# A change to a kernel

A Trainium2 kernel in raw Bass. Each change is traced through the code before it is run; then its result is given, and at the end why.

## The inputs

From the reference program:

~~~python
kernel_name = 'mk_xattn_ffn_d2_seqx_r4_82f186'
~~~

The reference program's inputs, by name, type and shape:

~~~text
x: float32 [4, 1024, 256]
ctx_1024: float32 [4, 77, 256]
mask_BxS2_ik0: int32 [4, 77]
L0_xattn_W_Q: float32 [256, 256]
L0_xattn_b_Q: float32 [256]
L0_xattn_W_K: float32 [256, 256]
L0_xattn_b_K: float32 [256]
L0_xattn_W_V: float32 [256, 256]
L0_xattn_b_V: float32 [256]
L0_xattn_W_O: float32 [256, 256]
L0_xattn_b_O: float32 [256]
L0_ffn_q_node_w: float32 [15, 256]
L0_ffn_q_node_b: float32 [15]
L0_ffn_q_w1: float32 [16, 256, 64]
L0_ffn_q_b1: float32 [16, 64]
L0_ffn_q_w2: float32 [16, 64, 256]
L0_ffn_q_b2: float32 [16, 256]
L0_ffn_k_node_w: float32 [15, 256]
L0_ffn_k_node_b: float32 [15]
L0_ffn_k_w1: float32 [16, 256, 64]
L0_ffn_k_b1: float32 [16, 64]
L0_ffn_k_w2: float32 [16, 64, 256]
L0_ffn_k_b2: float32 [16, 256]
L0_ffn_v_node_w: float32 [15, 256]
L0_ffn_v_node_b: float32 [15]
L0_ffn_v_w1: float32 [16, 256, 64]
L0_ffn_v_b1: float32 [16, 64]
L0_ffn_v_w2: float32 [16, 64, 256]
L0_ffn_v_b2: float32 [16, 256]
L1_xattn_q_w: float32 [256, 256]
L1_xattn_q_b: float32 [256]
L1_xattn_k_w: float32 [256, 256]
L1_xattn_k_b: float32 [256]
L1_xattn_v_w: float32 [256, 256]
L1_xattn_v_b: float32 [256]
L1_ffn_router_w: float32 [256, 8]
L1_ffn_router_b: float32 [8]
L1_ffn_w_c_fc: float32 [8, 256, 1024]
L1_ffn_b_c_fc: float32 [8, 1, 1024]
L1_ffn_w_gate: float32 [8, 256, 1024]
L1_ffn_b_gate: float32 [8, 1, 1024]
L1_ffn_w_c_proj: float32 [8, 1024, 256]
L1_ffn_b_c_proj: float32 [8, 1, 256]
~~~

## The kernel

This version passes the check below. Parts that the changes do not touch are left out, as marked.

~~~python
import concourse.bass as bass
from concourse import mybir
from contextlib import ExitStack
F32 = mybir.dt.float32
BF16 = mybir.dt.bfloat16
I32 = mybir.dt.int32
U32 = mybir.dt.uint32
ALU = mybir.AluOpType
ACT = mybir.ActivationFunctionType
AX = mybir.AxisListType
P = 128
B, SEQ, D = 4, 1024, 256
NT = B * SEQ // P
TPB = SEQ // P
GT = 4
DC = D // P
HEADS, DK, CTX = 16, 16, 77
HH = HEADS // 2
# ... lines 19 to 28 left out
SET_TILES = NT + LEAVES
SET_ROWS = SET_TILES * P
FS = 8
GB = 2
WS = 4
IT_SET = SET_TILES // FS
W1W = DC * LEAF_W + 2
ZR = 16
# ... lines 37 to 47 stand in the diff
    def __init__(self, eng, sem):
        self.eng, self.sem, self.base, self.n = eng, sem, 0, 0
    def restart(self, base):
        self.base, self.n = base, 0
    def count(self, ins):
        self.n += 1
        ins.then_inc(self.sem, 1)
    def wait(self):
        self.eng.wait_ge(self.sem, self.base + self.n)
# ... lines 57 to 59 left out
def xattn_ffn_kernel(nc, x_in, ctx_in, mask_in, xa, ffn, moe, out):
    es = ExitStack()
    with es:
        def sb(name, shape, dt=F32, scope=es):
            return scope.enter_context(nc.sbuf_tensor(name, shape, dt))
        def pb(name, shape, dt=F32, scope=es):
            return scope.enter_context(nc.psum_tensor(name, shape, dt))
        def sem(name):
            return es.enter_context(nc.semaphore(name))
        x = sb("x", [P, NT, D])
        ident = sb("ident", [P, P])
# ... lines 71 to 73 left out
        nw = sb("nw", [P, 2, NT])
        stat_all = sb("stat_all", [P, NT, 6])
        mean_all = sb("mean_all", [P, NT])
        rstd_all = sb("rstd_all", [P, NT])
# ... lines 78 to 89 left out
        zq = sb("zq", [P, NT, D])
# ... lines 91 to 94 left out
        onehot = sb("onehot", [P, NT, LEAVES3], BF16)
        before = sb("before", [P, NT + 1, LEAVES3], BF16)
# ... lines 97 to 101 left out
        expert_id = sb("expert_id", [P, EXPERTS])
        trash = sb("trash", [P, B, TOPK * TPB])
        scan_on = sb("scan_on", [P, EXPERTS, TOPK * TPB])
        cnt_i = sb("cnt_i", [P, LEAVES3], I32)
        padded, incl, base = (sb(n, [P, LEAVES3]) for n in ("padded", "incl", "base"))
        rowt = sb("rowt", [P, TPB, LEAVES3])
        rowf = sb("rowf", [P, 3, TPB])
        row_i = sb("row_i", [P, 3, NT], U32)
        leaff = sb("leaff", [1, 3, SET_TILES])
        leaf_i = sb("leaf_i", [1, 3 * SET_TILES], I32)
        routerw = sb("routerw", [P, DC, EXPERTS])
        routerb = sb("routerb", [P, EXPERTS])
        logit = sb("logit", [P, NT, EXPERTS])
        best = sb("best", [P, NT, 8])
        best_i = sb("best_i", [P, NT, 8], U32)
        choice = sb("choice", [P, NT, TOPK])
        prob = sb("prob", [P, TOPK, NT])
        ohs = sb("ohs", [P, B, EXPERTS, TOPK * TPB], BF16)
        ohb = sb("ohb", [P, B, EXPERTS, TOPK * TPB], BF16)
        upto = sb("upto", [P, EXPERTS, TOPK * TPB])
        xrow = sb("xrow", [P, TOPK * TPB])
        rankt = sb("rankt", [P, EXPERTS, TOPK * TPB])
        rankf = sb("rankf", [P, TOPK * TPB])
        read_i = sb("read_i", [P, B, TOPK * TPB], U32)
# ... lines 126 to 133 stand in the diff
            ctx_sb = sb("ctx_sb", [CTX, B, D], scope=r1)
            ctxT = sb("ctxT", [P, DC, B * CTX], scope=r1)
            wk = {L: sb(f"wk_{L}", [P, DC, D], scope=r1) for L in "ac"}
            wv = {L: sb(f"wv_{L}", [P, DC, D], scope=r1) for L in "ac"}
            kT = {L: sb(f"kT_{L}", [P, DC, B * CTX], scope=r1) for L in "ac"}
# ... lines 139 to 173 left out
                psum_exp = sb("psum_exp", [P, 4], scope=r3)
        with ExitStack() as r5:
            wc = sb("wc", [P, 2, DC, HID], scope=r5)
            wg = sb("wg", [P, 2, DC, HID], scope=r5)
            wp = sb("wp", [P, 2, HID // P, D], scope=r5)
# ... lines 179 to 192 stand in the diff
        psM = pb("psM", [P, 512])
        s_x0 = sem("x_batch0_loaded")
        s_ctx, s_x, s_w, s_mask = sem("ctx_loaded"), sem("x_loaded"), sem("weights_loaded"), sem("mask_loaded")
        s_ident, s_const, s_hs = sem("ident_ready"), sem("consts_ready"), sem("headsel_ready")
        s_poolc = sem("pool_chain")
        p_ctxT, p_ctxTc, p_k, p_kc, p_v, p_vc = (sem(n) for n in
            ("ctxT_done", "ctxT_copied", "k_done", "k_copied", "v_done", "v_copied"))
        s_kb = {L: sem(f"kb_ready_{L}") for L in "ac"}
        s_neg = sem("neg_ready")
        s_out = sem("out_stored")
        s_dve = sem("dve_chain")
        N_ = {}
        for L in "ac":
            for n in ("yT_done", "yT_copied", "q_done", "q_copied", "scores_done", "shifted", "exp_done",
                      "prT_done", "prT_copied", "pv_done", "o_ready", "oT_done", "oT_copied", "wo_done",
                      "y_ready", "x_biased", "x_updated", "chain"):
                N_[L, n] = sem(f"{L}_{n}")
        for L in "bd":
            for n in ("z_ready", "zT_done", "zT_copied", "node_done", "scores_used", "rank_done", "chain"):
                N_[L, n] = sem(f"{L}_{n}")
        for n in ("zT_done", "zT_copied", "w_copied", "h_done", "h_copied", "y_done", "y_copied"):
            N_["f", n] = sem(f"f_{n}")
        for n in ("tr_done", "tr_copied", "scores_done", "bias_ready", "exp_done", "pT_done", "pT_copied", "pv_done",
                  "x_updated", "chain"):
            N_["g", n] = sem(f"g_{n}")
        s_node, s_zeros, s_zfill, s_tables = sem("node_loaded"), sem("zeros_ready"), sem("zero_filled"), sem("tables_ready")
# ... lines 219 to 226 stand in the diff
        s_yload = [sem(f"outputs_gathered{u}") for u in range(GS)]
        s_rows, s_leaf = sem("rows_ready"), sem("leaf_table_ready")
        s_scat = [sem(f"scattered{s}") for s in range(3)]
        s_qgath, s_kgath, s_vgath = sem("queries_gathered"), sem("keys_gathered"), sem("values_gathered")
        s_leafw = [sem(f"leaf_weights_loaded{s}") for s in range(3)]
        s_zload = [sem(f"tiles_loaded{g}") for g in range(FS // GB)]
        s_ystore = [sem(f"y_stored{g}") for g in range(FS // GB)]
# ... lines 234 to 240 left out
        def prep_loads_act(act):
# ... lines 242 to 248 left out
            act.dma_start(x[:, TPB:NT, :], x_v[:, TPB:NT, :]).then_inc(s_x, 16)
        N_W = 14
        def prep_pool(pool):
            ch = Link(pool, s_poolc)
            ch(nc.gpsimd.memset(ident[:], 0.0))
            nc.gpsimd.affine_select(out=ident[:], in_=ident[:], compare_op=ALU.not_equal, fill=1.0, base=0,
                                    pattern=[[-1, P]], channel_multiplier=1).then_inc(s_ident, 1)
            ch(nc.gpsimd.memset(headsel[:], 1.0 / DK ** 0.5))
            ch(nc.gpsimd.affine_select(out=headsel[:], in_=headsel[:], compare_op=ALU.is_ge, fill=0.0, base=0,
                                       pattern=[[-DK, HH]], channel_multiplier=1))
            nc.gpsimd.affine_select(out=headsel[:], in_=headsel[:], compare_op=ALU.is_ge, fill=0.0, base=DK - 1,
                                    pattern=[[DK, HH]], channel_multiplier=-1).then_inc(s_hs, 1)
# ... lines 261 to 266 left out
        def key_blocks(eng, e, L, copied):
            eng.wait_ge(p_kc, copied)
            for b in range(B):
                for j in range(DC):
                    e.tensor_tensor(
# ... lines 272 to 274 left out
                        op=ALU.mult).then_inc(s_kb[L], 1)
        def prep_pe(pe):
            pe.wait_ge(s_ident, 1)
            pe.wait_ge(s_ctx, 16)
            for b in range(B):
                for c in range(DC):
                    i = nc.tensor.transpose(psS[:, c, 0, b * CTX:(b + 1) * CTX], ctx_sb[:, b, c * P:(c + 1) * P],
                                            ident[0:CTX, 0:CTX])
# ... lines 283 to 291 left out
            for n, (L, b) in enumerate((L, b) for L in "ac" for b in range(B)):
                if n >= 2:
                    pe.wait_ge(p_vc, n - 1)
                for c in range(DC):
                    i = nc.tensor.matmul(psT[0:CTX, n % 2, 0:D], ctxT[:, c, b * CTX:(b + 1) * CTX],
                                         wv[L][:, c, :], start=(c == 0), stop=(c == DC - 1))
                i.then_inc(p_v, 1)
        def prep_act(act):
            for c in range(DC):
                act.wait_ge(p_ctxT, c + 1)
                nc.scalar.copy(ctxT[:, c, :], psS[:, c, 0, 0:B * CTX]).then_inc(p_ctxTc, 1)
# ... lines 303 to 307 left out
        def prep_dve(dve):
            dve.wait_ge(s_mask, 16)
            nc.vector.tensor_scalar(neg[:].rearrange("p b s -> p (b s)"), mask_sb[:], 0, NEG,
                                    ALU.is_gt, ALU.mult).then_inc(s_neg, 1)
            dve.wait_ge(s_w, 16 * N_W)
            for n, (L, b) in enumerate((L, b) for L in "ac" for b in range(B)):
                dve.wait_ge(p_v, n + 1)
                nc.vector.tensor_tensor(
                    out=vb[L][:, b, :, 0:DK],
                    in0=psT[0:CTX, n % 2, 0:D].rearrange("p (h d) -> p h d", h=HEADS),
                    in1=bv_bc[L][:].rearrange("p (h d) -> p h d", h=HEADS), op=ALU.add).then_inc(p_vc, 1)
# ... lines 319 to 358 left out
        def front_act(act, L, G, g2, f):
            if f < GT:
                act.wait_ge(N_[L, "yT_done"], GT * G + f + 1)
                nc.scalar.copy(sa["yT"][:, :, f * P:(f + 1) * P],
                               psM[:, 0:D].rearrange("p (c t) -> p c t", c=DC)).then_inc(N_[L, "yT_copied"], 1)
# ... lines 364 to 368 left out
        def xattn_pe(pe, L):
# ... lines 370 to 435 left out
            else:
                pe.wait_ge(N_["g", "tr_copied"], TPB + 2 * NT)
# ... lines 438 to 489 left out
        def normalise(dst, T, m, r):
            return nc.vector.tensor_scalar(dst, x[:, T, :], m, r, ALU.subtract, ALU.mult)
        def xattn_dve(dve, L):
# ... lines 493 to 499 left out
            def step(b, k, first, last):
                n = STEPS * b + k
                if 3 <= k + (0 if first else 3) and k - 3 < STEPS:
                    par, tp, j = (k - 3) % 2, ((k - 3) // 2) % 2, (k - 3) % 2
                    dve.wait_ge(N_[L, "pv_done"], n - 2)
                    pv = psO[:, 0:HH * VW].rearrange("p (h d) -> p h d", h=HH)
                    ch(nc.vector.reciprocal(sa["rinv"][:, par, :], pv[:, :, DK]))
                    if j == 0 and not (first and k < 7):
                        dve.wait_ge(N_[L, "oT_done" if L == "a" else "x_updated"], TPB * b + (k - 3) // 2 - 1)
                    nc.vector.tensor_tensor(
                        out=sa["o"][:, tp, j * P:(j + 1) * P].rearrange("p (h d) -> p h d", h=HH),
                        in0=pv[:, :, 0:DK], in1=sa["rinv"][:, par, :].unsqueeze(2).broadcast_to([P, HH, DK]),
                        op=ALU.mult).then_inc(N_[L, "o_ready"], 1)
                if L == "a" and k % 2 == 1 and not (first and k < 7):
# ... lines 514 to 516 left out
                    nc.vector.tensor_tensor(out=x[:, T, :], in0=psM[:, 0:D], in1=x[:, T, :], op=ALU.add)\
# ... lines 518 to 543 left out
            else:
                dve.wait_ge(N_["g", "x_updated"], NT)
# ... lines 546 to 553 left out
        def xattn_pool(pool, L):
            if L == "a":
                with pool.Fori(0, NT) as T:
                    pool.wait_ge(N_["a", "y_ready"], T + 1)
                    nc.gpsimd.tensor_tensor(out=x[:, T, :], in0=x[:, T, :], in1=bo_bc[:], op=ALU.add)\
                        .then_inc(N_["a", "x_biased"], 1)
            else:
                with pool.Fori(0, NT // 2) as t2:
                    for u in range(2):
                        pool.wait_ge(N_["c", "o_ready"], 4 * t2 + 2 * u + 2)
                        nc.gpsimd.tensor_tensor(out=x[:, 2 * t2 + u, :], in0=x[:, 2 * t2 + u, :],
                                                in1=sa["o"][:, u, :], op=ALU.add).then_inc(N_["c", "x_updated"], 1)
        def route_sync(sp):
            sp.dma_start(nodew[:], ffn["node_w"].rearrange("(c p) n -> p c n", p=P)).then_inc(s_node, 16)
            sp.dma_start(nodeb[:], ffn["node_b"].partition_broadcast(P)).then_inc(s_node, 16)
            sp.dma_start(routerw[:], moe["router_w"].rearrange("(c p) n -> p c n", p=P)).then_inc(s_node, 16)
            sp.dma_start(routerb[:], moe["router_b"].partition_broadcast(P)).then_inc(s_node, 16)
# ... lines 571 to 581 stand in the diff
            ch(nc.gpsimd.affine_select(out=tri[:], in_=tri[:], compare_op=ALU.is_ge, fill=0.0, base=0,
                                       pattern=[[1, P]], channel_multiplier=-1))
            ch(nc.gpsimd.memset(ones_bf[:], 1.0))
            ch(nc.gpsimd.memset(before[:, 0, :], 0.0))
            ch(nc.gpsimd.memset(ones_row[:], 1.0))
            for s in range(3):
                ch(nc.gpsimd.memset(set_leaf0[:, s, :], float(s % 2 * LEAVES)))
            ch(nc.gpsimd.iota(tile_row[:], pattern=[[P, SET_TILES]], base=0, channel_multiplier=0,
                              allow_small_or_imprecise_dtypes=True))
            ch(nc.gpsimd.memset(scan_on[:], 1.0))
# ... lines 592 to 598 stand in the diff
                m = nc.tensor.transpose(psT[:, k % 2, c * P:(c + 1) * P], zq[:, T, c * P:(c + 1) * P], ident[:])
            m.then_inc(N_[L, "zT_done"], 1)
        def score_bank(b):
            return (psO, psM)[b % 2]
        def route_pe(pe, L, w, width, after):
            def scores(b, k):
# ... lines 605 to 626 left out
        def route_act(act, L):
            def body(b, first):
                for k in range(TPB):
                    T = TPB * b + k
                    act.wait_ge(N_[L, "zT_done"], T + 1)
                    if not (first and k < 2):
                        act.wait_ge(N_[L, "node_done"], T - 1)
                    nc.scalar.copy(zT_of[L][:, k % 2], psT[:, k % 2, 0:D].rearrange("p (c t) -> p c t", c=DC))\
                        .then_inc(N_[L, "zT_copied"], 1)
            body(0, True)
            with act.Fori(1, B) as b:
                body(b, False)
        def route_norm(L, b):
            for T in range(TPB * b, TPB * (b + 1)):
                normalise(zq[:, T, :], T, mean_all[:, T:T + 1], rstd_all[:, T:T + 1]).then_inc(N_[L, "z_ready"], 1)
# ... lines 642 to 648 left out
        def tree_dve(dve):
            ch = Link(dve, N_["b", "chain"])
            dve.wait_ge(s_node, 64)
            dve.wait_ge(s_zfill, N_ZFILL)
            dve.wait_ge(N_["a", "x_updated"], NT)
            dve.wait_ge(s_tables, 1)
            ch(nc.vector.tensor_scalar(nodeb[:], nodeb[:], -1.0, None, ALU.mult))
            def batch(b):
# ... lines 657 to 665 left out
                ch.count(nc.vector.tensor_scalar(p1[:, :, 0], bv[:, :, 0], -1.0, 1.0, ALU.mult, ALU.add))
                ch(nc.vector.tensor_scalar(p1[:, :, 1], bv[:, :, 0], 1.0, None, ALU.mult))
                for l in range(1, DEPTH):
# ... lines 669 to 674 left out
                    ch(nc.vector.tensor_tensor(out=dst[:, :, :, 1], in0=src, in1=bv[:, :, w - 1:2 * w - 1], op=ALU.mult))
# ... lines 676 to 690 left out
            for b in range(B):
# ... lines 692 to 697 left out
                nc.vector.tensor_copy(row_i[:, :, b * TPB:(b + 1) * TPB], rowf[:]).then_inc(s_rows, 1)
# ... lines 699 to 703 left out
            nc.vector.tensor_tensor(out=leaf_i[:].rearrange("p (s t) -> p s t", s=3), in0=leaff[:],
                                    in1=set_leaf0[:], op=ALU.add).then_inc(s_leaf, 1)
        def rank_pe(pe):
            pe.wait_ge(s_before, NT)
# ... lines 708 to 715 left out
        def scatter_pool(pool):
            pool.wait_ge(s_zfill, N_ZFILL)
            pool.wait_ge(N_["b", "z_ready"], NT)
            for s in range(3):
                for T in range(NT):
                    if s == 0 and T % TPB == 0:
                        pool.wait_ge(s_rows, T // TPB + 1)
                    nc.gpsimd.indirect_dma_start(
                        out=sorted_in[s][:, :], out_offset=bass.IndirectOffsetOnAxis(ap=row_i[:, s, T:T + 1], axis=0),
                        in_=zq[:, T, :], in_offset=None).then_inc(s_scat[s], 16)
        def gather(pool, dst, s, T, done):
            nc.gpsimd.indirect_dma_start(
                out=dst, out_offset=None, in_=sorted_out[s][:, :],
                in_offset=bass.IndirectOffsetOnAxis(ap=row_i[:, s, T:T + 1], axis=0)).then_inc(done, 16)
        def gather_pool(pool):
            for s in range(3):
                pool.wait_ge(s_scat[s], 16 * NT)
# ... lines 733 to 770 left out
        def ffn_sync(sp):
            def rows(buf, it, g):
                return buf[bass.ds((it * FS + g * GB) * P, GB * P), :].rearrange("(u p) d -> p u d", p=P)
            def load(s, it, g):
                sp.dma_start(zt[:, g * GB:(g + 1) * GB, :], rows(sorted_in[s], it, g)).then_inc(s_zload[g], 16)
            def store(s, it, g):
                sp.wait_ge(N_["f", "y_copied"], s * SET_TILES + (it * FS + (g + 1) * GB))
                sp.dma_start(rows(sorted_out[s], it, g), yt[:, g * GB:(g + 1) * GB, :]).then_inc(s_ystore[g], 16)
            sp.wait_ge(N_["a", "x_updated"], NT)
# ... lines 780 to 782 left out
            for s in range(3):
                sp.wait_ge(s_leafw[s], 32)
                sp.wait_ge(s_scat[s], 16 * NT)
# ... lines 786 to 942 left out
        def sa_act(act):
            def copy_key(b, k, n):
                act.wait_ge(N_["g", "tr_done"], n)
                nc.scalar.copy(kTs[:, b % 2, :, k * P:(k + 1) * P],
                               psM[:, 0:D].rearrange("p (c t) -> p c t", c=DC)).then_inc(N_["g", "tr_copied"], 1)
# ... lines 948 to 951 left out
            def step(b, k, first, last):
# ... lines 953 to 965 left out
                if k - 1 < TPB and not (first and k < 1):
                    if not (first and k < 3):
                        act.wait_ge(N_["g", "pv_done"], n - 2)
                    for h in range(2):
                        act.wait_ge(N_["g", "pT_done"], 2 * (n - 1) + h + 1)
                        nc.scalar.copy(pgT[:, (k - 1) % 2, 4 * h:4 * h + 4, :],
                                       psT[:, h, :].rearrange("p (q t) -> p q t", q=4)).then_inc(N_["g", "pT_copied"], 1)
# ... lines 973 to 976 left out
        def sa_dve(dve):
            ch = Link(dve, N_["g", "chain"])
            def step(b, k, first, last):
                n = TPB * b + k
                if k < TPB:
                    dve.wait_ge(N_["g", "scores_done"], n + 1)
                    par = k % 2
                    ch(nc.vector.tensor_reduce(smax[:, par:par + 1], psS[:, par].rearrange("p h s -> p (h s)"),
# ... lines 985 to 987 left out
                    nc.vector.tensor_scalar(nmax[:, par:par + 1], smax[:, par:par + 1], -SA_SCALE, None, ALU.mult)\
                        .then_inc(N_["g", "bias_ready"], 1)
                if k - 2 < TPB and not (first and k < 2):
# ... lines 991 to 993 left out
                    nc.vector.scalar_tensor_tensor(x[:, T, :], psO[:, 0:D], rsum[:, k % 2:k % 2 + 1], x[:, T, :],
                                                   ALU.mult, ALU.add).then_inc(N_["g", "x_updated"], 1)
            sa_bodies(dve, step, ch, per=2 * TPB)
        def topk_pe(pe, b):
            pe.wait_ge(s_ohs, b + 1)
            o = psS[:, b // 2, b % 2, 0:EXPERTS * TOPK * TPB]
            nc.tensor.matmul(o, tri[:], ohs[:, b].rearrange("p e q -> p (e q)"), start=True, stop=False)
            nc.tensor.matmul(o, ones_bf[:], ohb[:, b].rearrange("p e q -> p (e q)"), start=False, stop=True)\
                .then_inc(s_xrank, 1)
        def topk_act(act):
            act.wait_ge(s_gap, B)
            nc.scalar.activation(prob[:, 1, :], prob[:, 1, :], ACT.Exp).then_inc(s_gexp, 1)
        def topk_dve(dve):
            ch = Link(dve, N_["d", "chain"])
            dve.wait_ge(N_["c", "x_updated"], NT)
            dve.wait_ge(s_node, 16 * 4)
            def batch(b):
                tiles = slice(TPB * b, TPB * (b + 1))
                dve.wait_ge(N_["d", "node_done"], TPB * (b + 1))
                nc.vector.tensor_tensor(
                    out=logit[:, tiles, :],
                    in0=score_bank(b)[:, 0:TPB * EXPERTS].rearrange("p (t e) -> p t e", t=TPB),
                    in1=routerb[:].unsqueeze(1).broadcast_to([P, TPB, EXPERTS]), op=ALU.add)\
# ... lines 1017 to 1023 left out
                nc.vector.tensor_tensor(out=prob[:, 1, tiles], in0=best[:, tiles, 1], in1=best[:, tiles, 0], op=ALU.subtract)\
                    .then_inc(s_gap, 1)
                ch.wait()
                ch(nc.vector.tensor_copy(choice[:, tiles, :], best_i[:, tiles, 0:TOPK]))
                for k in range(TOPK):
                    ch.count(nc.vector.tensor_tensor(
                        out=ohs[:, b, :, k * TPB:(k + 1) * TPB],
                        in0=choice[:, tiles, k].unsqueeze(1).broadcast_to([P, EXPERTS, TPB]),
                        in1=expert_id[:].unsqueeze(2).broadcast_to([P, EXPERTS, TPB]), op=ALU.is_equal))
                ch.wait()
                ch(nc.vector.tensor_tensor_scan(upto[:].rearrange("p e q -> p (e q)"), scan_on[:].rearrange("p e q -> p (e q)"),
                                                ohs[:, b].rearrange("p e q -> p (e q)"), 0.0, ALU.mult, ALU.add))
# ... lines 1036 to 1042 stand in the diff
                    in1=ohs[:, b], op=ALU.mult))
                ch(nc.vector.tensor_reduce(rankf[:], rankt[:].rearrange("p e q -> p q e"), AX.X, ALU.add))
                ch(nc.vector.scalar_tensor_tensor(xrow[:], rankf[:], float(CAP), xrow[:], ALU.min, ALU.add))
                nc.vector.tensor_copy(read_i[:, b, :], xrow[:]).then_inc(s_rows, 1)
                ch(nc.vector.tensor_scalar(rankf[:], rankf[:], float(CAP), None, ALU.is_le))
                ch(nc.vector.tensor_tensor(out=xrow[:], in0=xrow[:], in1=trash[:, b, :], op=ALU.subtract))
                ch(nc.vector.tensor_tensor(out=xrow[:], in0=xrow[:], in1=rankf[:], op=ALU.mult))
                nc.vector.tensor_tensor(out=write_i[:, b, :], in0=xrow[:], in1=trash[:, b, :], op=ALU.add).then_inc(s_rows, 1)
            route_dve(ch, "d", batch)
            dve.wait_ge(s_gexp, 1)
            ch(nc.vector.tensor_scalar(prob[:, 0, :], prob[:, 1, :], 1.0, None, ALU.add))
            ch(nc.vector.reciprocal(prob[:, 0, :], prob[:, 0, :]))
            ch(nc.vector.tensor_tensor(out=prob[:, 1, :], in0=prob[:, 1, :], in1=prob[:, 0, :], op=ALU.mult))
        def dispatch_pool(pool):
            for b in range(B):
                pool.wait_ge(s_rows, B + 2 * (b + 1))
# ... lines 1059 to 1070 stand in the diff
        def turns(eng, body):
            body(0, True, False)
            with eng.Fori(1, EP - 1) as t:
                body(t, False, False)
            body(EP - 1, False, True)
        def moe_sync(sp):
            def load(e, q):
                sp.dma_start(wc[:, q], moe["w_c"][e].rearrange("(c p) h -> p c h", p=P)).then_inc(s_wload[q], 16)
                sp.dma_start(wg[:, q], moe["w_g"][e].rearrange("(c p) h -> p c h", p=P)).then_inc(s_wload[q], 16)
# ... lines 1080 to 1127 stand in the diff
                for q in range(2):
                    for blk, (c0, w) in enumerate(BLOCKS):
                        pos = q * NB + blk
# ... lines 1131 to 1137 stand in the diff
                                pe.wait_ge(N_["e", "gated"], n - 1)
                            for which, wt in enumerate((wc, wg)):
                                for c in range(DC):
                                    m = nc.tensor.matmul(psS[:, m_ % 2, which, 0:w], wt[:, q, c, m_ * P:(m_ + 1) * P],
                                                         xT[:, par, c, 0:w], start=(c == 0), stop=(c == DC - 1))
                                m.then_inc(N_["e", "hg_done"], 1)
                            if m_ == 1 and not (first and pos == 0):
                                pq, pblk = divmod(pos - 1, NB) if pos else (1, NB - 1)
                                outputs(t if pos else t - 1, pq, pblk, first)
                            if m_ == 4:
                                nq, nblk = divmod(pos + 1, NB)
                                if nq < 2:
                                    transposes(t, nq, nblk, first)
                                elif not last:
                                    transposes(t + 1, 0, 0, False)
                if last:
# ... lines 1154 to 1173 stand in the diff
                        pos = q * NB + blk
                        for m_ in range(HCH):
                            n = (t * 2 * NB + pos) * HCH + m_
                            act.wait_ge(N_["e", "hg_done"], 2 * n + 1)
                            if not (first and pos == 0 and m_ < 2):
                                act.wait_ge(N_["e", "gated"], n - 1)
                            nc.scalar.activation(hb[:, m_ % 2, 0:w], psS[:, m_ % 2, 0, 0:w], ACT.Identity,
                                                 bias=bcg[:, q, m_:m_ + 1]).then_inc(N_["e", "h_ready"], 1)
                            if m_ == 0:
                                if pos or not first:
                                    silu(n - 1, (pos + 1) % 2, HCH - 1, BLOCKS[(pos - 1) % NB][1], first)
                            else:
# ... lines 1186 to 1192 stand in the diff
                                if nq < 2:
                                    copies(t, nq, nblk)
                                elif not last:
                                    copies(t + 1, 0, 0)
                if last:
                    silu(EP * 2 * NB * HCH - 1, 1, HCH - 1, BLOCKS[NB - 1][1], False)
            copies(0, 0, 0)
            turns(act, body)
# ... lines 1201 to 1214 stand in the diff
                    for blk, (c0, w) in enumerate(BLOCKS):
                        pos = q * NB + blk
                        for m_ in range(HCH):
                            n = (t * 2 * NB + pos) * HCH + m_
                            dve.wait_ge(N_["e", "hg_done"], 2 * n + 2)
                            dve.wait_ge(N_["e", "h_ready"], n + 1)
                            if not (first and pos == 0 and m_ < 2):
                                dve.wait_ge(N_["e", "silu_done"], n - 1)
                            nc.vector.scalar_tensor_tensor(hg[:, m_ % 2, 0:w], psS[:, m_ % 2, 1, 0:w],
                                                           bcg[:, q, HCH + m_:HCH + m_ + 1], hb[:, m_ % 2, 0:w],
                                                           ALU.add, ALU.mult).then_inc(N_["e", "gated"], 1)
                            if m_ == 1 and not (first and pos == 0):
                                pq, pblk = divmod(pos - 1, NB) if pos else (1, NB - 1)
# ... lines 1228 to 1261 stand in the diff
                sp.dma_start(out_v[:, bass.ds(g * GS, GS), :], x[:, bass.ds(g * GS, GS), :]).then_inc(s_out, 16)
            sp.wait_ge(s_out, 16 * (NT // GS))
        block = es.enter_context(nc.Block())
        @block.sync
        def _(sp):
# ... lines 1267 to 1304 left out
        def _(pe):
# ... lines 1306 to 1312 left out
            route_pe(pe, "d", routerw, EXPERTS, lambda b: topk_pe(pe, b))
            moe_pe(pe)
def kernel(**inputs):
# ... lines 1316 to 1320 left out
    def dram(name, a=None):
        a = np.ascontiguousarray(inputs[name] if a is None else a)
        arrays[f"in_{name}"] = a
        return nc.dram_tensor(f"in_{name}", a.shape, mybir.dt.from_np(a.dtype), kind="ExternalInput").ap()
# ... lines 1325 to 1362 left out
~~~

## The check

Each version is built for the chip and then run in the instruction-level simulator with its race detector on. The run must end, and the outputs must be finite and agree with the reference within bounds. A version can fail by a data race, a semaphore race, a deadlock, NaN or inf, wrong values, a read of memory that it has not written, or a refusal by the build. The simulator fills memory that was never written with NaN and refuses most reads of bytes that still belong to an earlier tile. The race detector takes semaphore waits and drains, with what follows from them, as order. Queue order serves between TensorE's matmuls and transposes, except in the row-tile case below; on another engine it does not order a compute instruction's write after an earlier compute instruction's read, whatever the distance. It also counts as data races, when nothing orders them, two engines on one PSUM bank and 32-partition quadrant, reads included; two matmuls from different row tiles of one tiling mode into one bank and quadrant; and two Pool instructions in which different Q7 cores both read or both write the same 16 partitions, the cores being counted from each operand's start partition. A wait on an engine's compute instruction covers its earlier compute instructions. Most reads of SBUF or PSUM bytes last written under another tensor's name are refused, padding included.

## Change 1, to the kernel above

~~~diff
--- before.py
+++ after.py
@@ -37,11 +37,15 @@
 SA_SCALE = D ** -0.5
 EXPERTS, TOPK = 8, 2
 CAP = int(1.2 * TOPK * SEQ // EXPERTS)
-SLOTS = B * CAP
+PASSES = 2
+BP = B // PASSES
+NTP = NT // PASSES
+SLOTS = BP * CAP
 ROW_TRASH = EXPERTS * SLOTS
-SLOT_ROWS = ROW_TRASH + TOPK * NT * P
-SLOT_FILL = 10240
+SLOT_ROWS = ROW_TRASH + TOPK * NTP * P
+SLOT_FILL = 6144
 HID = 1024
+BT = 3
 YS = 5
 GS = 4
 class Link:
@@ -126,8 +130,8 @@
         write_i = sb("write_i", [P, B, TOPK * TPB], U32)
         sorted_in, sorted_out = ([nc.dram_tensor(f"sorted_{d}{s}", [SET_ROWS, D], F32, kind="Internal").ap()
                                   for s in range(3)] for d in ("in", "out"))
-        slots_in = nc.dram_tensor("slots_in", [SLOT_ROWS, D], F32, kind="Internal").ap()
-        slots_out = nc.dram_tensor("slots_out", [EXPERTS * SLOTS, D], F32, kind="Internal").ap()
+        slots_in, slots_out = ([nc.dram_tensor(f"slots_{d}{p}", [rows, D], F32, kind="Internal").ap()
+                                for p in range(PASSES)] for d, rows in (("in", SLOT_ROWS), ("out", EXPERTS * SLOTS)))
         with ExitStack() as r1:
             kb["a"] = sb("kb_a", [P, B, DC, HH, CTX], scope=r1)
             vb["a"] = sb("vb_a", [CTX, B, HEADS, VW], scope=r1)
@@ -179,14 +183,15 @@
             bcg = sb("bcg", [P, 2, 2 * HID // P], scope=r5)
             bp = sb("bp", [P, 2, D], scope=r5)
             xr = sb("xr", [P, 2, -(-SLOTS // P), D], scope=r5)
-            xT = sb("xT", [P, 2, DC, 512], scope=r5)
-            hb = sb("hb", [P, 2, 512], scope=r5)
-            hg = sb("hg", [P, 2, 512], scope=r5)
+            xT = sb("xT", [P, 2, DC, BT * P], scope=r5)
+            st1 = sb("st1", [P, HID // P, BT * P], scope=r5)
+            hb = sb("hb", [P, 2, BT * P], scope=r5)
+            hg = sb("hg", [P, 2, BT * P], scope=r5)
         dead = kb["c"][:].rearrange("p b j h s -> p (b j h s)")
         yo = dead[:, 0:YS * D].rearrange("p (u d) -> p u d", u=YS)
         zT_of = {"b": zT, "d": dead[:, 4096:4096 + 2 * DC * P].rearrange("p (u c t) -> p u c t", u=2, c=DC)}
         yg = dead[:, YS * D:(YS + GS * TOPK) * D].rearrange("p (u k d) -> p u k d", u=GS, k=TOPK)
-        st = zq[:].rearrange("p t d -> p (t d)").rearrange("p (a m w) -> p a m w", a=2, m=HID // P)
+        st = [zq[:].rearrange("p t d -> p (t d)")[:, 0:HID // P * BT * P].rearrange("p (m w) -> p m w", m=HID // P), st1]
         psS = pb("psS", [P, 2, 2, 512])
         psT = pb("psT", [P, 2, 512])
         psO = pb("psO", [P, 512])
@@ -219,8 +224,9 @@
         for n in ("xT_done", "xT_copied", "hg_done", "h_ready", "gated", "silu_done", "o_done", "o_copied"):
             N_["e", n] = sem(f"e_{n}")
         s_before = sem("tiles_summed")
-        s_ohs, s_xrank, s_gap, s_gexp, s_disp, s_half, s_fin = (sem(n) for n in (
-            "onehots_ready", "slot_ranks_done", "gap_ready", "gap_exp_done", "dispatched", "first_added", "x_final"))
+        s_ohs, s_xrank, s_gap, s_gexp, s_half, s_fin = (sem(n) for n in (
+            "onehots_ready", "slot_ranks_done", "gap_ready", "gap_exp_done", "first_added", "x_final"))
+        s_disp = [sem(f"dispatched{p}") for p in range(PASSES)]
         s_wload = [sem(f"expert_loaded{q}") for q in range(2)]
         s_xload = [sem(f"slots_loaded{q}") for q in range(2)]
         s_ostore = [sem(f"o_stored{u}") for u in range(YS)]
@@ -571,11 +577,11 @@
             sp.wait_ge(s_zeros, 1)
             rows = zq[:, 0:ZR, :]
             n = P * ZR
-            for buf in (*sorted_in, slots_in[0:SLOT_FILL, :]):
+            for buf in (*sorted_in, *(s[0:SLOT_FILL, :] for s in slots_in)):
                 for i in range(buf.shape[0] // n):
                     sp.dma_start(buf[i * n:(i + 1) * n, :].rearrange("(p r) d -> p r d", p=P), rows)\
                         .then_inc(s_zfill, 16)
-        N_ZFILL = 16 * (3 * SET_ROWS + SLOT_FILL) // (P * ZR)
+        N_ZFILL = 16 * (3 * SET_ROWS + PASSES * SLOT_FILL) // (P * ZR)
         def consts_pool(pool, ch):
             nc.gpsimd.memset(zq[:, 0:ZR, :], 0.0).then_inc(s_zeros, 1)
             ch(nc.gpsimd.memset(tri[:], 1.0))
@@ -592,7 +598,8 @@
             ch(nc.gpsimd.memset(scan_on[:, :, 0:1], 0.0))
             ch(nc.gpsimd.iota(expert_id[:], pattern=[[1, EXPERTS]], base=0, channel_multiplier=0,
                               allow_small_or_imprecise_dtypes=True))
-            nc.gpsimd.iota(trash[:], pattern=[[P * TOPK * TPB, B], [P, TOPK * TPB]], base=ROW_TRASH, channel_multiplier=1,
+            nc.gpsimd.iota(trash[:].rearrange("p (h b) q -> p h b q", h=PASSES),
+                           pattern=[[0, PASSES], [P * TOPK * TPB, BP], [P, TOPK * TPB]], base=ROW_TRASH, channel_multiplier=1,
                            allow_small_or_imprecise_dtypes=True).then_inc(s_tables, 1)
         def transposed_z(pe, L, T, k):
             for c in range(DC):
@@ -1036,7 +1043,7 @@
                 nc.vector.tensor_tensor(out=ohb[:, b], in0=upto[:], in1=ohs[:, b], op=ALU.subtract).then_inc(s_ohs, 1)
                 for k in range(TOPK):
                     ch.count(nc.vector.tensor_scalar(xrow[:, k * TPB:(k + 1) * TPB], choice[:, tiles, k],
-                                                     float(SLOTS), float(b * CAP - 1), ALU.mult, ALU.add))
+                                                     float(SLOTS), float(b % BP * CAP - 1), ALU.mult, ALU.add))
                 dve.wait_ge(s_xrank, b + 1)
                 ch(nc.vector.tensor_tensor(
                     out=rankt[:], in0=psS[:, b // 2, b % 2, 0:EXPERTS * TOPK * TPB].rearrange("p (e q) -> p e q", e=EXPERTS),
@@ -1059,12 +1066,12 @@
                 for k in range(TOPK):
                     for t in range(TPB):
                         nc.gpsimd.indirect_dma_start(
-                            out=slots_in[:, :],
+                            out=slots_in[b // BP][:, :],
                             out_offset=bass.IndirectOffsetOnAxis(ap=write_i[:, b, k * TPB + t:k * TPB + t + 1], axis=0),
-                            in_=zq[:, b * TPB + t, :], in_offset=None).then_inc(s_disp, 16)
-        EP = EXPERTS // 2
+                            in_=zq[:, b * TPB + t, :], in_offset=None).then_inc(s_disp[b // BP], 16)
+        EP = PASSES * EXPERTS // 2
         ROWT = -(-SLOTS // P)
-        BLOCKS = [(c, min(512, SLOTS - c)) for c in range(0, SLOTS, 512)]
+        BLOCKS = [(c, min(BT * P, SLOTS - c)) for c in range(0, SLOTS, BT * P)]
         HCH = HID // P
         def rows_of(i):
             return min(P, SLOTS - i * P)
@@ -1080,48 +1087,54 @@
                 sp.dma_start(bcg[:, q], moe["b_cg"][e]).then_inc(s_wload[q], 16)
                 sp.dma_start(wp[:, q], moe["w_p"][e].rearrange("(m p) n -> p m n", p=P)).then_inc(s_wload[q], 16)
                 sp.dma_start(bp[:, q], moe["b_p"][e].partition_broadcast(P)).then_inc(s_wload[q], 16)
-            def load_x(e, q):
+            def load_x(p, e, q):
                 n = (ROWT - 1) * P
-                sp.dma_start(xr[:, q, 0:ROWT - 1, :], slots_in[bass.ds(e * SLOTS, n), :].rearrange("(i p) d -> p i d", p=P))\
+                sp.dma_start(xr[:, q, 0:ROWT - 1, :], slots_in[p][bass.ds(e * SLOTS, n), :].rearrange("(i p) d -> p i d", p=P))\
                     .then_inc(s_xload[q], 16)
-                sp.dma_start(xr[0:SLOTS - n, q, ROWT - 1, :], slots_in[bass.ds(e * SLOTS + n, SLOTS - n), :])\
+                sp.dma_start(xr[0:SLOTS - n, q, ROWT - 1, :], slots_in[p][bass.ds(e * SLOTS + n, SLOTS - n), :])\
                     .then_inc(s_xload[q], 16)
             sp.wait_ge(N_["c", "x_updated"], NT)
             for q in range(2):
                 load(q, q)
-            sp.wait_ge(s_disp, 16 * TOPK * NT)
+            sp.wait_ge(s_disp[0], 16 * TOPK * NTP)
             for q in range(2):
-                load_x(q, q)
-            with sp.Fori(1, EP) as t:
+                load_x(0, q, q)
+            with sp.Fori(1, EP // 2) as t:
                 for q in range(2):
                     sp.wait_ge(N_["e", "o_copied"], t * (2 * ROWT) + (q - 1) * ROWT)
                     load(2 * t + q, q)
-                    load_x(2 * t + q, q)
+                    load_x(0, 2 * t + q, q)
+            with sp.Fori(0, EP // 2) as t:
+                for q in range(2):
+                    sp.wait_ge(N_["e", "o_copied"], t * (2 * ROWT) + (EP * ROWT + (q - 1) * ROWT))
+                    load(2 * t + q, q)
+                    sp.wait_ge(s_disp[1], 16 * TOPK * NTP)
+                    load_x(1, 2 * t + q, q)
         def moe_pe(pe):
             NB = len(BLOCKS)
             def transposes(t, q, blk, first):
                 if blk == 0:
                     pe.wait_ge(s_xload[q], 32 * (t + 1))
-                for i in range(blk * 4, min(blk * 4 + 4, ROWT)):
+                for i in range(blk * BT, min(blk * BT + BT, ROWT)):
                     n = t * (2 * ROWT) + (q * ROWT + i)
                     if not (first and n < 2):
                         pe.wait_ge(N_["e", "xT_copied"], n - 1)
                     r = rows_of(i)
                     for c in range(DC):
-                        m = nc.tensor.transpose(psT[:, i % 2, c * P:c * P + r], xr[0:r, q, i, c * P:(c + 1) * P], ident[0:r, 0:r])
+                        m = nc.tensor.transpose(psT[:, (q * ROWT + i) % 2, c * P:c * P + r], xr[0:r, q, i, c * P:(c + 1) * P], ident[0:r, 0:r])
                     m.then_inc(N_["e", "xT_done"], 1)
             def outputs(t, q, blk, first):
-                for i in range(blk * 4, min(blk * 4 + 4, ROWT)):
+                for i in range(blk * BT, min(blk * BT + BT, ROWT)):
                     n = t * (2 * ROWT) + (q * ROWT + i)
                     r = rows_of(i)
-                    if i == blk * 4:
+                    if i == blk * BT:
                         pe.wait_ge(N_["e", "silu_done"], ((t * 2 + q) * NB + blk + 1) * HCH)
                     if not (first and n < 2):
                         pe.wait_ge(N_["e", "o_copied"], n - 1)
                     par = (q * NB + blk) % 2
-                    po = (psO, psM)[i % 2]
+                    po = (psO, psM)[(q * ROWT + i) % 2]
                     for m_ in range(HCH):
-                        m = nc.tensor.matmul(po[0:r, 0:D], st[:, par, m_, (i % 4) * P:(i % 4) * P + r], wp[:, q, m_, :],
+                        m = nc.tensor.matmul(po[0:r, 0:D], st[par][:, m_, (i % BT) * P:(i % BT) * P + r], wp[:, q, m_, :],
                                              start=(m_ == 0), stop=(m_ == HCH - 1))
                     m.then_inc(N_["e", "o_done"], 1)
             def body(t, first, last):
@@ -1131,7 +1144,7 @@
                         par = pos % 2
                         if blk == 0:
                             pe.wait_ge(s_wload[q], 80 * (t + 1))
-                        pe.wait_ge(N_["e", "xT_copied"], t * (2 * ROWT) + (q * ROWT + min(blk * 4 + 4, ROWT)))
+                        pe.wait_ge(N_["e", "xT_copied"], t * (2 * ROWT) + (q * ROWT + min(blk * BT + BT, ROWT)))
                         for m_ in range(HCH):
                             n = (t * 2 * NB + pos) * HCH + m_
                             if not (first and pos == 0 and m_ < 2):
@@ -1154,20 +1167,21 @@
                     outputs(t, 1, NB - 1, False)
             pe.wait_ge(s_xload[0], 32)
             transposes(0, 0, 0, True)
+            pe.wait_ge(s_rows, 3 * B)
             turns(pe, body)
         def moe_act(act):
             NB = len(BLOCKS)
             def copies(t, q, blk):
-                for i in range(blk * 4, min(blk * 4 + 4, ROWT)):
+                for i in range(blk * BT, min(blk * BT + BT, ROWT)):
                     n = t * (2 * ROWT) + (q * ROWT + i)
                     r = rows_of(i)
                     act.wait_ge(N_["e", "xT_done"], n + 1)
-                    nc.scalar.copy(xT[:, (q * NB + blk) % 2, :, (i % 4) * P:(i % 4) * P + r],
-                                   psT[:, i % 2, 0:DC * P].rearrange("p (c t) -> p c t", c=DC)[:, :, 0:r])\
+                    nc.scalar.copy(xT[:, (q * NB + blk) % 2, :, (i % BT) * P:(i % BT) * P + r],
+                                   psT[:, (q * ROWT + i) % 2, 0:DC * P].rearrange("p (c t) -> p c t", c=DC)[:, :, 0:r])\
                         .then_inc(N_["e", "xT_copied"], 1)
             def silu(n, par, m_, w, first):
                 act.wait_ge(N_["e", "gated"], n + 1)
-                nc.scalar.activation(st[:, par, m_, 0:w], hg[:, m_ % 2, 0:w], ACT.Silu).then_inc(N_["e", "silu_done"], 1)
+                nc.scalar.activation(st[par][:, m_, 0:w], hg[:, m_ % 2, 0:w], ACT.Silu).then_inc(N_["e", "silu_done"], 1)
             def body(t, first, last):
                 for q in range(2):
                     for blk, (c0, w) in enumerate(BLOCKS):
@@ -1186,7 +1200,7 @@
                                 if m_ == 1 and not (first and pos < 2):
                                     a, b_ = divmod(pos - 2, NB) if pos >= 2 else (1, pos - 2 + NB)
                                     tt = t if pos >= 2 else t - 1
-                                    act.wait_ge(N_["e", "o_done"], tt * (2 * ROWT) + (a * ROWT + min(b_ * 4 + 4, ROWT)))
+                                    act.wait_ge(N_["e", "o_done"], tt * (2 * ROWT) + (a * ROWT + min(b_ * BT + BT, ROWT)))
                                 silu(n - 1, pos % 2, m_ - 1, w, first)
                             if m_ == 4:
                                 nq, nblk = divmod(pos + 1, NB)
@@ -1201,14 +1215,14 @@
         def moe_dve(dve):
             NB = len(BLOCKS)
             def outputs(t, q, blk, first):
-                for i in range(blk * 4, min(blk * 4 + 4, ROWT)):
+                for i in range(blk * BT, min(blk * BT + BT, ROWT)):
                     n = t * (2 * ROWT) + (q * ROWT + i)
                     r = rows_of(i)
                     dve.wait_ge(N_["e", "o_done"], n + 1)
                     if not (first and n < YS):
                         k = (2 * t + q) * (ROWT // YS) + i // YS
                         dve.wait_ge(s_ostore[i % YS], k * 16)
-                    nc.vector.tensor_tensor(out=yo[0:r, i % YS, :], in0=(psO, psM)[i % 2][0:r, 0:D], in1=bp[0:r, q, :],
+                    nc.vector.tensor_tensor(out=yo[0:r, i % YS, :], in0=(psO, psM)[(q * ROWT + i) % 2][0:r, 0:D], in1=bp[0:r, q, :],
                                             op=ALU.add).then_inc(N_["e", "o_copied"], 1)
             def body(t, first, last):
                 for q in range(2):
@@ -1228,34 +1242,55 @@
                                 outputs(t if pos else t - 1, pq, pblk, first)
                 if last:
                     outputs(t, 1, NB - 1, False)
-            turns(dve, body)
-            with dve.Fori(0, NT // GS) as g:
+            def combine(T, g, u):
+                dve.wait_ge(s_yload[u], 32 * (g + 1))
+                nc.vector.scalar_tensor_tensor(x[:, T, :], yg[:, u, 0, :], prob[:, 0, bass.ds(T, 1)], x[:, T, :],
+                                               ALU.mult, ALU.add).then_inc(s_half, 1)
+                dve.wait_ge(s_half, T + 1)
+                nc.vector.scalar_tensor_tensor(x[:, T, :], yg[:, u, 1, :], prob[:, 1, bass.ds(T, 1)], x[:, T, :],
+                                               ALU.mult, ALU.add).then_inc(s_fin, 1)
+            body(0, True, False)
+            with dve.Fori(1, EP // 2 + 1) as t:
+                body(t, False, False)
+            with dve.Fori(EP // 2 + 1, EP - 1) as t:
+                body(t, False, False)
                 for u in range(GS):
-                    T = g * GS + u
-                    dve.wait_ge(s_yload[u], 32 * (g + 1))
-                    ch_fin = nc.vector.scalar_tensor_tensor(x[:, T, :], yg[:, u, 0, :], prob[:, 0, bass.ds(T, 1)], x[:, T, :],
-                                                            ALU.mult, ALU.add)
-                    ch_fin.then_inc(s_half, 1)
-                    dve.wait_ge(s_half, T + 1)
-                    nc.vector.scalar_tensor_tensor(x[:, T, :], yg[:, u, 1, :], prob[:, 1, bass.ds(T, 1)], x[:, T, :],
-                                                   ALU.mult, ALU.add).then_inc(s_fin, 1)
+                    combine((t - EP // 2 - 1) * GS + u, t - EP // 2 - 1, u)
+            body(EP - 1, False, True)
+            for u in range(GS):
+                combine((EP // 2 - 2) * GS + u, EP // 2 - 2, u)
+            with dve.Fori(EP // 2 - 1, NT // GS) as g:
+                for u in range(GS):
+                    combine(g * GS + u, g, u)
         def moe_pool(pool):
-            with pool.Fori(0, EXPERTS) as e:
+            def store(p, e, n):
                 for i in range(ROWT):
                     r = rows_of(i)
-                    pool.wait_ge(N_["e", "o_copied"], e * ROWT + i + 1)
-                    pool.dma_start(slots_out[bass.ds(e * SLOTS + i * P, r), :], yo[0:r, i % YS, :])\
+                    pool.wait_ge(N_["e", "o_copied"], n * ROWT + i + 1)
+                    pool.dma_start(slots_out[p][bass.ds(e * SLOTS + i * P, r), :], yo[0:r, i % YS, :])\
                         .then_inc(s_ostore[i % YS], 16)
-            for u in range(YS):
-                pool.wait_ge(s_ostore[u], 16 * EXPERTS * ROWT // YS)
-            for T in range(NT):
+            def pass_stored(p):
+                for u in range(YS):
+                    pool.wait_ge(s_ostore[u], 16 * (p + 1) * EXPERTS * ROWT // YS)
+            def gathers(T):
                 if T >= GS:
                     pool.wait_ge(s_fin, T - GS + 1)
                 for k in range(TOPK):
                     nc.gpsimd.indirect_dma_start(
-                        out=yg[:, T % GS, k, :], out_offset=None, in_=slots_out[:, :],
+                        out=yg[:, T % GS, k, :], out_offset=None, in_=slots_out[T // NTP][:, :],
                         in_offset=bass.IndirectOffsetOnAxis(ap=read_i[:, T // TPB, k * TPB + T % TPB:k * TPB + T % TPB + 1], axis=0))\
                         .then_inc(s_yload[T % GS], 16)
+            with pool.Fori(0, EXPERTS) as e:
+                store(0, e, e)
+            pass_stored(0)
+            for e in range(EXPERTS):
+                store(1, e, EXPERTS + e)
+                if e % 2:
+                    for u in range(GS):
+                        gathers(e // 2 * GS + u)
+            pass_stored(1)
+            for T in range(NTP, NT):
+                gathers(T)
         def final_sync(sp):
             with sp.Fori(0, NT // GS) as g:
                 sp.wait_ge(s_fin, g * GS + GS)
~~~

### Trace

1. Hunks in order.
- Constants: `PASSES = 2`, BP = 2, NTP = 16. With CAP = 307, SLOTS = 614, ROW_TRASH = 4912, SLOT_ROWS = 9008, SLOT_FILL = 6144, BT = 3.
- DRAM: `slots_in` and `slots_out` become two tensors each.
- SBUF: `xT`, `hb`, `hg` narrow to 384 columns, `st1` is new, and `st[0]` is the first 3072 floats of `zq`.
- Semaphores: `s_disp` becomes two.
- Zero fill and `N_ZFILL` cover both slot buffers. The `trash` iota repeats per pass.
- `xrow` offset uses `b % BP`. Dispatch goes to `slots_in[b // BP]`.
- EP = 8, ROWT = 5, BLOCKS = (0,384), (384,230), so NB = 2.
- `moe_sync`: two load loops. `moe_pe`: bank parity `(q * ROWT + i) % 2`, plus a wait on `s_rows`. `moe_act`, `moe_dve`: same indices.
- DVE combines and Pool gathers of pass 0 move into pass 1.

2. Rows. The largest slot row is 7*614 + 613 = 4911. The trash iota reaches 4912 + 2048 + 1920 + 127 = 9007, inside 9008, and is distinct within a pass. The step-0 leading dimension gives both passes the same rows, but of different tensors. The view is [128, 2, 2, 16], matching the three pattern dims. The fill covers 6144 ≥ 4912 rows in three DMAs of 2048; two buffers give 6 × 16 = 96, which equals 16*12288/2048. Loads read only rows below 4912, all zero-filled, and `scatter_pool` has waited on `s_zfill` before the writes.

3. Space. Removed per partition: xr 20480, xT 8192, hb and hg 8192, together 36864. New: xr 10240, xT 6144, st1 12288, hb and hg 6144, together 34816. It shrinks.

4. Does `st[0]` overwrite `zq` rows that dispatch still reads? `st[0]` covers 3072 floats, tiles 0 to 11. Those tiles go to pass 0. ACT writes it after `hg_done`, which follows `xT_copied`, `s_xload`, and SP's `sp.wait_ge(s_disp[0], 16 * TOPK * NTP)`. That is 512, the full total of 32 DMAs, so all reads of tiles 0 to 15 have ended. Tiles 16 to 31, still being dispatched, are not touched. `st1` is a tensor of its own, written by ACT before PE reads it.

5. Can the early start disturb routing of batches 2 and 3? `topk_pe` leaves ranks in all four `psS` banks, which DVE reads for `rankt`. Formerly the full dispatch wait covered that; now `s_disp[0]` covers only batches 0 and 1. The added `pe.wait_ge(s_rows, 3 * B)` asks for 12. `s_rows` gets 4 from the tree and 2 per batch, and the twelfth is batch 3's `write_i`, after its `rankt` read. The wait stands before `turns`, hence before any matmul into `psS`, `psO` or `psM`. Only `transposes(0, 0, 0, True)` precedes it, into `psT`. ACT is the printed reader of `psT` in routing, and `moe_pe` follows all of `route_pe`. The wait for the last `zT_copied` lies in left-out lines, but `s_ohs` of batch 3, awaited by `topk_pe`, follows DVE's wait on `node_done` for all 32 tiles, and those scores consume ACT's copies. The new access is therefore covered.

6. Bank parity. ROWT is 5, so a bank chosen by `i % 2` would repeat: tile 4 of q = 0 and tile 0 of q = 1 would share a bank. The new `(q * ROWT + i) % 2` equals n % 2, because n = 10t + 5q + i. PE waits for `xT_copied` n - 1 and `o_copied` n - 1, thus for tile n - 2, the previous user of that bank. ACT and DVE use the same expression. The PSUM rule that two engines must not meet in a bank and quadrant is kept.

7. Blocks. Tile 3 lands at columns 0 to 128 and tile 4 at 128 to 230 (102 rows), matching w = 230. `pos` runs 0 to 3 with par = blk. At pos 0 the ACT wait uses divmod (1, 0): (t-1)*10 + 5 + 3 outputs, the last use of `st[0]`. At pos 1 it is (1, 1), all 10. At pos 2, (0, 0): 3. The trailing silu uses `BLOCKS[(pos - 1) % NB]`, 230 at pos 0 and 2. The final call uses par 1, right for pos 3.

8. SP loads. First loop t = 1..3, experts 2 to 7, waits 10t + 5(q-1), the outputs of the previous expert in that buffer. Second loop t = 0: 40 - 5 = 35 for q = 0 and 40 for q = 1; t = 3: 65 and 70. These equal the first formula at global t + 4. PE asks 80(t+1) of `s_wload` and 32(t+1) of `s_xload`; eight loads per q supply 640 and 256. Could PE block SP? Transposes for t + 1 at pos 3, m_ 4 need outputs (t, 0), issued by pos 2, m_ 1. Those for q = 1 at pos 1 need outputs (t-1, 1), issued at pos 0. Both come earlier. The `s_disp[1]` wait depends only on routing and Pool's dispatch, placed before MoE stores.

9. `yo` slots. k = 2t + q since ROWT // YS = 1. Output (t, q, i) waits 16(2t+q) on `s_ostore[i]`, exactly the earlier stores of slot i, one in flight at a time. `pass_stored(0)` waits 128 and `pass_stored(1)` 256, exact totals at those points. The Trainium skill's SBUF-to-DRAM completion rule, full count means landed, holds here, so gathers read settled rows. Each expert stores 4 × 128 + 102 = 614 rows, so every gathered row is written.

10. Do the interleaved Pool and DVE waits form a cycle? Pool after e = 1 (needs `o_copied` 50, made in DVE's body 5, pos 0) gathers T 0 to 3. DVE after body 5 combines group 0, waiting 32. In between, body 5's own outputs need stores through expert n = 10 at most, whose store comes after gathers 0 to 3, and those need no `s_fin`.
 - Pool e = 3 stores n = 11 (`o_copied` 60, body 6 pos 0), then gathers T 4 to 7 wait `s_fin` 1 to 4, given after body 5. Body 6 pos 3 needs n = 12, stored after that.
 - DVE after body 6 combines group 1, served. Pool e = 5 needs 70, body 7 pos 0, then `s_fin` 5 to 8, given. Body 7 pos 3 needs n = 14, e = 6, reachable.
 - After body 7, group 2 is combined from T 8 to 11. Pool e = 7 then waits `s_fin` 9 to 12, given; group 3 follows.
 - `Fori(3, 8)` takes groups 3 to 7; Pool takes T 16 to 31. All 32 tiles appear once. No cycle.

11. Races in the combine. `yg` slot T % 4 is refilled only after `s_fin` T - 3; `s_yload` rises 32 per group, and the next group waits for the last combine. The two updates of `x` are separated by `dve.wait_ge(s_half, T + 1)`. `prob` is final before `moe_dve` starts, its last op being waited on by `ch`. `yo` is floats 0 to 1280 of `dead` and `yg` 1280 to 3328, so they do not overlap. `final_sync` waits `s_fin` 4g + 4.

12. Values. `xrow` = choice*614 + (b % 2)*307 - 1 + min(rank, 307); writer and reader pick the tensor by b // 2 and T // 16, which agree. Expert weights are reloaded for pass 1 as `2 * t + q`. Operands are the same kinds as before, with dynamic indices such as (t - 5)*4 + u starting at 0.

13. Weighing. No step leaves a fault. The riskiest new access is PE's first matmul into `psS` while batches 2 and 3 may still be routing, closed by `pe.wait_ge(s_rows, 3 * B)`; next is the `zq` alias, closed by the tile 0 to 11 extent and the full `s_disp[0]` wait. The forecast is a pass.

Verdict before the run: it passes the check (chance of passing: 88 in 100).

### Result

The version passed the check.

## Why change 1 passed

A near version failed with a data race:

~~~text
RaceCondition: Single-core race (core 0)
WRITE(zq) without proper synchronization with prior op READ(zq) that updates dispatched1 to 144, but this WRITE only waited on dispatched1 >= 0. The prior op is SDMA packets on SWDGE queue 0 (qPoolDynamic) engines 0,1,2,3,4,5,6,7,8,9,10,11,12,13,14,15 (#232 on engine 0).
Prior Instruction I-1509 :  PL DMACopy out=[dt.float32@slots_in1_set:[[256, 9008], [1, 256]]] in=[dt.float32@zq_set+4096:[[8192, 128], [1, 256]], dt.uint32@write_i_set+40:[[64, 128], [1, 1]], R[Pool_last_index_1507]] queue=qPoolDynamic mode=Copy oob_is_err=True cce_op=AluOpType.bypass single_packet=False ant_dge_precooked=False  update:S[dispatched1]+=16
[cut]
~~~

From that version to this one:

~~~diff
--- before.py
+++ after.py
@@ -185,4 +185,5 @@
             xr = sb("xr", [P, 2, -(-SLOTS // P), D], scope=r5)
             xT = sb("xT", [P, 2, DC, BT * P], scope=r5)
+            st1 = sb("st1", [P, HID // P, BT * P], scope=r5)
             hb = sb("hb", [P, 2, BT * P], scope=r5)
             hg = sb("hg", [P, 2, BT * P], scope=r5)
@@ -191,5 +192,5 @@
         zT_of = {"b": zT, "d": dead[:, 4096:4096 + 2 * DC * P].rearrange("p (u c t) -> p u c t", u=2, c=DC)}
         yg = dead[:, YS * D:(YS + GS * TOPK) * D].rearrange("p (u k d) -> p u k d", u=GS, k=TOPK)
-        st = zq[:].rearrange("p t d -> p (t d)").rearrange("p (a m w) -> p a m w", a=2, m=HID // P)
+        st = [zq[:].rearrange("p t d -> p (t d)")[:, 0:HID // P * BT * P].rearrange("p (m w) -> p m w", m=HID // P), st1]
         psS = pb("psS", [P, 2, 2, 512])
         psT = pb("psT", [P, 2, 512])
@@ -1134,5 +1135,5 @@
                     po = (psO, psM)[(q * ROWT + i) % 2]
                     for m_ in range(HCH):
-                        m = nc.tensor.matmul(po[0:r, 0:D], st[:, par, m_, (i % BT) * P:(i % BT) * P + r], wp[:, q, m_, :],
+                        m = nc.tensor.matmul(po[0:r, 0:D], st[par][:, m_, (i % BT) * P:(i % BT) * P + r], wp[:, q, m_, :],
                                              start=(m_ == 0), stop=(m_ == HCH - 1))
                     m.then_inc(N_["e", "o_done"], 1)
@@ -1181,5 +1182,5 @@
             def silu(n, par, m_, w, first):
                 act.wait_ge(N_["e", "gated"], n + 1)
-                nc.scalar.activation(st[:, par, m_, 0:w], hg[:, m_ % 2, 0:w], ACT.Silu).then_inc(N_["e", "silu_done"], 1)
+                nc.scalar.activation(st[par][:, m_, 0:w], hg[:, m_ % 2, 0:w], ACT.Silu).then_inc(N_["e", "silu_done"], 1)
             def body(t, first, last):
                 for q in range(2):
~~~

The easiest break was the MoE starting while pass 1 is still being dispatched out of `zq`. Before expert work begins, the only dispatch wait on SP is `sp.wait_ge(s_disp[0], 16 * TOPK * NTP)`, which is 512 and covers reads of tiles 0 to 15. The wait on `s_disp[1]` comes only in the second load loop. `pe.wait_ge(s_rows, 3 * B)` shows that the indices are ready, not that the dispatch DMAs have read `zq`.

The near version split all 8192 floats of `zq` into two halves, so `st[:, 1]` began at element 4096, the first of tile 16. The message names a read at `zq_set+4096`, indices at `write_i_set+40` and dispatched1 reaching 144. That is the ninth pass-1 DMA: batch 2, k = 1, tile 16. The later write had waited only for dispatched1 >= 0. The message does not name the writer; it is likely ACT's Silu at odd `par`.

Now `st[0]` takes floats 0 to 3071, tiles 0 to 11, which `s_disp[0]` covers. The odd blocks go to `st1`, a tensor of their own, so no Silu output lands on tiles 16 to 31. The deciding rule comes from the message: a write over a DMA's source must be ordered after that DMA's read, here through a wait on the semaphore which that DMA updates.

The trace in hindsight. The forecast was right. Step 4 decided it: "Tiles 16 to 31, still being dispatched, are not touched", with the 512 wait covering tiles 0 to 11. The near run confirms that this was a real hazard, though step 13 ranked it second, behind the matmul into `psS`. 

Step 5's remark on `psT` noted left-out lines and replaced them with the `node_done` argument. Step 11 relied on the body of `ch`, which is left out. The pass settles for the simulator that the `psS` handover, the bank parity and the interleaved Pool and DVE waits raise no race or deadlock there; nothing follows for a chip.

To carry over. When work is split into passes that overlap, and a scratch view aliases a DMA source, compute which tiles each half of the view covers and check that the semaphore awaited before the first write counts every DMA that reads those tiles.
